# A change to a kernel

A Trainium2 kernel in raw Bass. Each change is traced through the code before it is run; then its result is given, and at the end why.

## The inputs

From the reference program:

~~~python
kernel_name = 'mk_early_fusion_d4_tok_img1024_r4_9e746f'
~~~

The reference program's inputs, by name, type and shape:

~~~text
x: float32 [16, 3, 96, 96]
txt: float32 [16, 77, 256]
L0_tok_W1: float32 [768, 256]
L0_tok_b1: float32 [256]
L0_tok_W2: float32 [256, 256]
L0_tok_b2: float32 [256]
L0_attn_W_dt: float32 [256, 256]
L0_attn_b_dt: float32 [256]
L0_attn_W_B: float32 [16, 256]
L0_attn_W_C: float32 [16, 256]
L0_attn_D_param: float32 [256]
L0_attn_A_log: float32 [256, 16]
L0_attn_gamma: float32 [256]
L0_attn_beta: float32 [256]
L0_ffn_gate_w: float32 [15, 256]
L0_ffn_fc1_w: float32 [15, 512, 256]
L0_ffn_fc1_b: float32 [15, 512]
L0_ffn_geglu_mult: float32 [15, 256]
L0_ffn_fc2_w: float32 [15, 256, 256]
L0_ffn_fc2_b: float32 [15, 256]
L0_ffn_s_fc1_w: float32 [1024, 256]
L0_ffn_s_fc1_b: float32 [1024]
L0_ffn_s_geglu_mult: float32 [512]
L0_ffn_s_fc2_w: float32 [256, 512]
L0_ffn_s_fc2_b: float32 [256]
L1_attn_W_f: float32 [768, 256]
L1_attn_b_f: float32 [768]
L1_attn_W_down: float32 [256, 384]
L1_ffn_W_fc: float32 [1024, 256]
L1_ffn_ln_w: float32 [1024]
L1_ffn_ln_b: float32 [1024]
L1_ffn_W_proj: float32 [256, 1024]
L2_attn_W_theta: float32 [64, 256]
L2_attn_W_phi: float32 [64, 256]
L2_attn_W_g: float32 [256, 256]
L2_ffn_w_gate: float32 [1024, 256]
L2_ffn_w_up: float32 [1024, 256]
L2_ffn_w_down: float32 [256, 1024]
L3_attn_params: float32 [16, 136]
L3_attn_Wv: float32 [256, 256]
L3_attn_bv: float32 [256]
L3_attn_Wo: float32 [256, 256]
L3_attn_bo: float32 [256]
L3_ffn_w_router: float32 [256, 8]
L3_ffn_w1: float32 [8, 256, 1024]
L3_ffn_b1: float32 [8, 1024]
L3_ffn_w2: float32 [8, 1024, 256]
L3_ffn_b2: float32 [8, 256]
~~~

## The kernel

This version passes the check below. Parts that the changes do not touch are left out, as marked.

~~~python
import numpy as np
import concourse.bass as bass
from concourse import mybir
from contextlib import ExitStack
F32 = mybir.dt.float32
F16 = mybir.dt.float16
I32 = mybir.dt.int32
U32 = mybir.dt.uint32
ALU = mybir.AluOpType
ACT = mybir.ActivationFunctionType
AX = mybir.AxisListType
NB = 16
L = 113
LP = 36
D = 256
KC = D // 128
GB = 4
NG = NB // GB
GT = GB * L
T = NB * L
WS = 64.0
ROWS = ((0, 112), (112, 1))
EPS = 1e-5
# ... lines 24 to 29 left out
class Chain:
    def __init__(self, eng, sem, base=0):
        self.eng, self.sem, self.base, self.n = eng, sem, base, 0
    def step(self, ins):
        ins.then_inc(self.sem, 1)
        self.n += 1
        self.eng.wait_ge(self.sem, self.base + self.n)
class Stage:
    available, resting = [], []
    def __init__(self, nc, name):
        self.nc, self.name, self.ctx, self.sems = nc, name, ExitStack(), []
    def __enter__(self):
        return self
    def sb(self, name, shape, dt=F32):
        return self.ctx.enter_context(self.nc.sbuf_tensor(f"{self.name}_{name}", shape, dt))
    def ps(self, name, shape, dt=F32):
        return self.ctx.enter_context(self.nc.psum_tensor(f"{self.name}_{name}", shape, dt))
    def sem(self, name):
        number = Stage.available.pop(0)
        self.sems.append(self.nc.alloc_semaphore(f"{self.name}_{name}", number))
        return self.sems[-1]
# ... lines 51 to 60 left out
def split_weights(st, core, loads, again=()):
# ... lines 62 to 66 left out
    hi_done = st.sem("weights_hi")
# ... lines 68 to 83 left out
    def __init__(self, nc):
        self.nc, self.ctx = nc, ExitStack()
    def sb(self, name, shape, dt=F32):
        return self.ctx.enter_context(self.nc.sbuf_tensor(name, shape, dt, side="right"))
# ... lines 88 to 90 left out
    def __init__(self, st, tag, loads):
        self.loads = loads
        self.buf = [st.sb(f"{tag}_{load[0]}_f32", list(load[1].shape)) for load in loads]
        self.landed = [st.sem(f"{tag}_{load[0]}_landed") for load in loads]
        self.hi_done = st.sem(f"{tag}_hi")
# ... lines 96 to 98 left out
    def high(self, act, n):
        act.wait_ge(self.landed[n], 16)
        act.activation(self.loads[n][2], self.buf[n][:], ACT.Copy, scale=WS).then_inc(self.hi_done, 1)
    def low(self, dve, n):
        dve.wait_ge(self.hi_done, n + 1)
        dve.scalar_tensor_tensor(self.loads[n][3], self.buf[n][:], WS, self.loads[n][2], ALU.mult, ALU.subtract)
# ... lines 105 to 130 left out
        dram, out, scale = self.mats[i]
# ... lines 132 to 138 left out
        cols = slice(h * n, (h + 1) * n)
# ... lines 140 to 153 left out
    FC = 4
    def __init__(self, early):
        FC = self.FC
        self.s1_hi, self.s1_lo = (early.sb(f"shared_{n}", [128, KC, 2 * FC * 128], F16) for n in ("s1_hi", "s1_lo"))
        self.s2_hi, self.s2_lo = (early.sb(f"shared_{n}", [128, FC, D], F16) for n in ("s2_hi", "s2_lo"))
        self.b1 = early.sb("shared_b1", [128, 2 * FC])
        self.b2_hi, self.b2_lo = early.sb("shared_b2_hi", [1, D], F16), early.sb("shared_b2_lo", [1, D], F16)
class GruWeights:
    EC = 3
    def __init__(self, early):
        EC = self.EC
        self.wf_hi, self.wf_lo = (early.sb(f"gru_{n}", [128, KC, 2 * EC * 128], F16) for n in ("wf_hi", "wf_lo"))
        self.wd_hi, self.wd_lo = (early.sb(f"gru_{n}", [128, EC, D], F16) for n in ("wd_hi", "wd_lo"))
        self.bf, self.nbf = early.sb("gru_bf", [128, 2 * EC]), early.sb("gru_nbf", [128, 2 * EC])
class GeluWeights:
    FC, HF = 8, 1024
    def __init__(self, early):
        self.wq, self.wp = early.sb("bg_wq", [128, KC, self.HF], F16), early.sb("bg_wp", [128, self.FC, D], F16)
        self.scales = early.sb("bg_scales", [128, 2])
        self.lnw, self.lnb = early.sb("bg_lnw", [128, self.FC]), early.sb("bg_lnb", [128, self.FC])
class LinearWeights:
    Z = 64
    def __init__(self, early):
        self.wt_hi, self.wt_lo = (early.sb(f"la_{n}", [128, KC, self.Z], F16) for n in ("wt_hi", "wt_lo"))
        self.wg_hi, self.wg_lo = (early.sb(f"la_{n}", [128, KC, self.Z + D], F16) for n in ("wg_hi", "wg_lo"))
class GluWeights:
    FC, HF = 8, 1024
    def __init__(self, early):
        self.wg, self.wu = (early.sb(f"glu_{n}", [128, KC, self.HF], F16) for n in ("wg", "wu"))
        self.wd = early.sb("glu_wd", [128, self.FC, D], F16)
        self.scales = early.sb("glu_scales", [128, 3])
# ... lines 185 to 198 left out
        self.d, self.w, self.g, FC = d, w, g, w.FC
# ... lines 200 to 204 left out
        self.bg = Ternary(st, "bg", [(d["w_fc"], flat(g.wq), g.scales[:, 0:1]), (d["w_proj"], flat(g.wp), g.scales[:, 1:2])],
                          lambda dve, out, tot, inv: dve.tensor_scalar(out, tot, inv, 1e-6, ALU.mult, ALU.add), 1)
# ... lines 207 to 263 left out
        self.d, self.gru = d, gru
# ... lines 265 to 286 left out
    def __init__(self, st, d, glu, mha):
        self.mha = mha
        self.glu = Ternary(st, "glu", [(d["w_gate"], flat(glu.wg), glu.scales[:, 0:1]),
                                       (d["w_up"], flat(glu.wu), glu.scales[:, 1:2]),
                                       (d["w_dn"], flat(glu.wd), glu.scales[:, 2:3])],
                           lambda dve, out, tot, inv: dve.tensor_scalar(out, tot, inv, 1e-5, ALU.mult, ALU.max), 3)
        self.row, self.heads = st.sb("row", [128, 1], I32), st.sb("heads", [128, mha.H], F16)
        self.numbered, self.masks, self.made = st.sem("numbered"), st.sem("row_masks"), st.sem("spread_made")
# ... lines 295 to 298 left out
        mha, MS = self.mha, 64.0
        pool.iota(self.row[:], pattern=[[0, 1]], base=0, channel_multiplier=1).then_inc(self.numbered, 1)
        self.glu.set_ones(pool)
        ch = Chain(pool, self.made)
        ch.step(pool.memset(self.heads[:], 0.0))
        for half in range(8):
# ... lines 305 to 312 left out
        mha = self.mha
# ... lines 314 to 359 left out
        b1 = st.sb("b1", [128, KC])
# ... lines 361 to 414 left out
                def step(at):
                    copy_tokens(at)
                    mw.low(dve, at)
# ... lines 418 to 444 left out
        six = st.sb("six", [L, NB, 6])
        s, dd, sd = st.sb("s", [L, NB]), st.sb("dd", [L, NB]), st.sb("sd", [L, NB])
        var = st.sb("var", [L, NB])
        counted, chain_sem = st.sem("counted"), st.sem("chain")
        var_ready, sd_ready = st.sem("var_ready"), st.sem("sd_ready")
# ... lines 450 to 466 left out
    me, m2e, mo, m2o = six[:, :, 1], six[:, :, 2], six[:, :, 4], six[:, :, 5]
# ... lines 468 to 473 left out
def stage_features(nc, core, name, src, affine=None, full=None, rows=None):
    with Stage(nc, name) as st:
        xr = [st.sb(f"xr{u}", [L, GB, D]) for u in range(2)]
        tp = [[st.ps(f"tp{u}{c}", [128, 512]) for c in range(KC)] for u in range(2)]
        normed, tp_ready, hi_done = st.sem("normed"), st.sem("tp_ready"), st.sem("hi_done")
# ... lines 479 to 485 left out
        with nc.Block() as block:
# ... lines 487 to 538 left out
            if rows is not None:
                @block.gpsimd
                def _(pool):
                    for i in range(NG // 2):
                        for u in range(2):
                            pool.wait_ge(row_hi, i * 2 + (u + 1))
                            pool.tensor_tensor(parts[u][:, :, 1, :], xr[u][:], parts[u][:, :, 0, :],
                                               ALU.subtract).then_inc(row_lo, 1)
                @block.sync
                def _(sp):
                    table = rows.rearrange("(g b t) n -> g t b n", b=GB, t=L)
                    with sp.Fori(0, NG // 2) as i:
                        for u in range(2):
                            sp.wait_ge(row_lo, i * 2 + (u + 1))
                            group = table[bass.ds(i * 2 + u, 1)].rearrange("a t b n -> (a t) b n")
                            split = parts[u][:].rearrange("p b a n -> p b (a n)").bitcast(F32)
                            for r, n in ROWS:
# ... lines 556 to 561 stand in the diff
        six = st.sb("six", [L, NB, 6])
        s, dd, sd, var = (st.sb(n, [L, NB]) for n in ("s", "dd", "sd", "var"))
        prod = [st.sb(f"prod{j}", [L, GB // 2, D]) for j in range(2)]
        landed, normed, counted = st.sem("skip_landed"), st.sem("normed"), st.sem("counted")
        chain_sem, pool_mul, pool_add = st.sem("chain"), st.sem("pool_mul"), st.sem("pool_add")
        var_ready, sd_ready = st.sem("var_ready"), st.sem("sd_ready")
        with nc.Block() as block:
# ... lines 569 to 572 left out
            def _(dve):
                for b in range(NB):
                    dve.tensor_scalar(core.xn[:, b, :], core.h[:, b, :], core.mean[:, b:b + 1], core.rstd[:, b:b + 1],
                                      ALU.subtract, ALU.mult).then_inc(normed, 1)
# ... lines 577 to 604 left out
def need(eng, sem, value):
    if not isinstance(value, int) or value > 0:
        eng.wait_ge(sem, value)
# ... lines 608 to 613 left out
        row, low = st.sb("row", [128, 1], I32), st.sb("low", [128, 1])
# ... lines 615 to 717 left out
    R = 4
    UN = KC * NS
    with Stage(nc, "scan") as st:
        bx, hs, ch = ([st.sb(f"{n}{r}", [128, GT]) for r in range(R)] for n in ("bx", "hs", "ch"))
        ct, yt = ([st.sb(f"{n}{r}", [128, GT]) for r in range(2)] for n in ("ct", "yt"))
        pb, py = ([st.ps(f"{n}{j}", [128, 512]) for j in range(2)] for n in ("pb", "py"))
# ... lines 724 to 763 left out
                def turn(q, c):
                    pe.wait_ge(y_out, q * KC + (c + 1))
                    need(pe, added, q * KC + c)
                    for j in range(GB):
                        last = pe.transpose(pt[0:L, j, :], yt[c][:, j * L:(j + 1) * L], core.ident[:])
                    last.then_inc(turned, 1)
# ... lines 770 to 840 left out
    def __init__(self, i, c, n=4):
        self.i, self.c, self.n, self.j = i, c, n, i * n + c
# ... lines 843 to 853 left out
class Moe:
    def __init__(self, name, experts, picks, in_chunks, hid_chunks, gelu, mult, norm):
        self.name, self.E, self.K, self.NF, self.FH = name, experts, picks, in_chunks, hid_chunks
        self.gelu, self.mult, self.norm = gelu, mult, norm
        self.blocks = (picks * T + 127 * experts) // 128
        self.blocks += 1 - self.blocks % 2
        self.words = -(-self.blocks // PACK)
        self.halves = 2 if KC * in_chunks * 128 > 1024 else 1
        self.steps = experts * self.halves
    def buffers(self, nc, ctx, weights):
        def sb(name, shape, dt, ctx=ctx):
            return ctx.enter_context(nc.sbuf_tensor(f"{self.name}_{name}", shape, dt))
        self.b1 = sb("b1", [128, self.E, self.NF], F32)
# ... lines 867 to 873 left out
        self.rows = nc.dram_tensor(f"{self.name}_rows", [T, D], F32, kind="Internal").ap()
# ... lines 875 to 888 left out
        self.landed, self.hi_done, self.lo_done = ([st.sem(f"w_{n}{p}") for p in range(depth)]
                                                   for n in ("landed", "hi", "lo"))
# ... lines 891 to 917 left out
    def high(self, act, at):
        b, uses = at.of(self.depth)
        act.wait_ge(self.landed[b], uses * 16 + 16)
        for dst, src, g in self.parts(at, self.w1h, self.w2h):
            ins = act.activation(dst, src.rearrange("p (a n) -> p a n", a=1), ACT.Copy if g is None
                                 else ACT.Identity, scale=WS if g is None else g)
        ins.then_inc(self.hi_done[b], 1)
# ... lines 925 to 940 left out
    def low(self, dve, at):
        b, uses = at.of(self.depth)
        dve.wait_ge(self.hi_done[b], uses + 1)
        for (dst, src, g), (hi, _, _) in zip(self.parts(at, self.w1l, self.w2l),
                                             self.parts(at, self.w1h, self.w2h)):
            ins = dve.scalar_tensor_tensor(dst, src.rearrange("p (a n) -> p a n", a=1),
                                           WS if g is None else g, hi, ALU.mult, ALU.subtract)
        ins.then_inc(self.lo_done[b], 1)
# ... lines 949 to 982 left out
        chain_sem, places = st.sem("chain"), st.sem("places")
# ... lines 984 to 1156 left out
def stage_experts(nc, core, m, prepare=None):
    N, NF, FH = m.blocks, m.NF, m.FH
    with Stage(nc, m.name + "x") as st:
        two, three, four = range(2), range(3), range(4)
# ... lines 1161 to 1163 left out
        b1 = [st.sb(f"b1{p}", [128, 1, NF]) for p in two]
        gate = [st.sb(f"gate{p}", [128, FH, 128]) for p in two] if m.gelu else None
        act32 = [st.sb(f"a{p}", [128, FH, 128]) for p in two]
        a_hi, a_lo = ([st.sb(f"{n}{r}", [128, FH, 128], F16) for r in three] for n in ("ah", "al"))
# ... lines 1168 to 1170 left out
        py = [st.ps(f"py{p}", [128, 512]) for p in two]
        idx_ready, gathered, turned = ([st.sem(f"{n}{p}") for p in four] for n in ("idx_ready", "gathered", "turned"))
        xb_ready, h_ready, b1_ready, gate_ready, a_ready, hi_ready, lo_ready, y_ready, y_out, stored = (
            [st.sem(f"{n}{p}") for p in two] for n in (
                "xb_ready", "h_ready", "b1_ready", "gate_ready", "a_ready", "hi_ready", "lo_ready", "y_ready",
                "y_out", "stored"))
# ... lines 1177 to 1197 left out
                def step(at):
                    gather(at + 3)
                    bias(at)
# ... lines 1201 to 1323 left out
                def low(n):
                    p, r = n % 2, n % 3
                    dve.wait_ge(a_ready[p], n // 2 + 1)
                    dve.wait_ge(hi_ready[p], n // 2 + 1)
                    if n >= 3:
                        dve.wait_ge(y_ready[(n - 3) % 2], (n - 3) // 2 + 1)
                    dve.tensor_tensor(a_lo[r][:], act32[p][:], a_hi[r][:], ALU.subtract).then_inc(lo_ready[p], 1)
# ... lines 1331 to 1360 left out
class Combine:
    def __init__(self, st, m):
        self.m = m
# ... lines 1364 to 1372 stand in the diff
            for k in range(m.K):
# ... lines 1374 to 1388 left out
def stage_combine(nc, core, m, out):
    with Stage(nc, m.name + "c") as st:
        combine = Combine(st, m)
        stored = st.sem("stored")
        rows = out.rearrange("b t d -> t b d")
        with nc.Block() as block:
            @block.sync
            def _(sp):
                for q in range(NG):
                    sp.wait_ge(combine.added, (q + 1) * GB)
# ... lines 1399 to 1406 left out
            def _(dve):
                for b in range(NB):
                    combine.add(dve, core, b // GB, b % GB)
def stage_shared(nc, core, d, m, w, middle):
    FC = w.FC
# ... lines 1412 to 1421 stand in the diff
            "x_ready", "g_ready", "gated", "a_ready", "hi_ready", "lo_ready"))
        o_ready, o_free = ([st.sem(f"{n}{p}") for p in two] for n in ("o_ready", "o_free"))
        combine = Combine(st, m)
        with nc.Block() as block:
            @block.sync
            def _(sp):
# ... lines 1428 to 1451 stand in the diff
                        tok = slice(j * L, (j + 1) * L)
                        for f in range(FC):
                            mm3(pe, po[p][:], a_hi[q % 2][:, f, tok], a_lo[q % 2][:, f, tok], s2_hi[:, f, :],
                                s2_lo[:, f, :], f == 0, False)
                        pe.matmul(po[p][:], core.ones16[0:1, 0:L], b2_hi[:], start=False, stop=False)
                        pe.matmul(po[p][:], core.ones16[0:1, 0:L], b2_lo[:], start=False,
                                  stop=True).then_inc(o_ready[p], 1)
# ... lines 1459 to 1466 stand in the diff
                    n = q * FC + f
                    act.wait_ge(a_ready, n + 1)
                    if f == 0 and q >= 2:
                        act.wait_ge(o_ready[0], (q - 1) * 2)
                        act.wait_ge(o_ready[1], (q - 1) * 2)
                    act.activation(a_hi[q % 2][:, f, :], a32[n % R][:], ACT.Copy).then_inc(hi_ready, 1)
                for q in range(NG):
                    for f in range(FC):
                        n = q * FC + f
# ... lines 1476 to 1487 stand in the diff
                    n = q * FC + f
                    dve.wait_ge(hi_ready, n + 1)
# ... lines 1490 to 1502 stand in the diff
                        dve.wait_ge(x_ready, n + 1)
# ... lines 1504 to 1518 stand in the diff
    with Stage(nc, "gru") as st:
# ... lines 1520 to 1525 stand in the diff
        pk, px = ([st.ps(f"{n}{p}", [128, 512]) for p in two] for n in ("pk", "px"))
        po = [st.ps(f"po{p}", [L, D]) for p in two]
        edges = st.sem("edges")
        k_ready, x_ready, sig_ready, sum_ready, drive_ready, scanned, hi_ready, lo_ready = (
            st.sem(n) for n in ("k_ready", "x_ready", "sig_ready", "sum_ready", "drive_ready", "scanned",
                                "hi_ready", "lo_ready"))
        o_ready, o_free = ([st.sem(f"{n}{p}") for p in two] for n in ("o_ready", "o_free"))
        N = NG * EC
        unit = lambda n: divmod(n, EC)
        groups = lambda t: t.rearrange("p (b t) -> p b t", t=L)
        with nc.Block() as block:
# ... lines 1537 to 1539 left out
            @block.gpsimd
            def _(pool):
# ... lines 1542 to 1548 stand in the diff
                    pe.wait_ge(lo_ready, q * EC + EC)
                    for j in tiles:
                        p2 = j % 2
                        need(pe, o_free[p2], q * 2 + j // 2)
                        for k in range(EC):
                            last = mm3(pe, po[p2][:], h_hi[q % 2][:, k, j, 1:LS], h_lo[q % 2][:, k, j, 1:LS],
                                       wd_hi[:, k, :], wd_lo[:, k, :], k == 0, k == EC - 1)
                        last.then_inc(o_ready[p2], 1)
                for n in range(N):
# ... lines 1558 to 1561 left out
                    for out, ee, sem in ((pk[p], e, k_ready), (px[p], EC + e, x_ready)):
                        for k in range(KC):
                            last = mm3(pe, out[:, 0:GT], wf_hi[:, k, ee * 128:(ee + 1) * 128],
                                       wf_lo[:, k, ee * 128:(ee + 1) * 128], core.xt_hi[:, k, cols],
                                       core.xt_lo[:, k, cols], k == 0, k == KC - 1)
# ... lines 1567 to 1574 stand in the diff
                def gates(n):
                    e, p = n % EC, n % 2
                    act.wait_ge(k_ready, n + 1)
                    need(act, scanned, n - 1)
                    act.activation(keep[p][:, :, 1:LS], groups(pk[p][:, 0:GT]), ACT.Sigmoid, bias=nbf[:, e:e + 1],
                                   scale=-1.0 / WS)
                    act.activation(zg[p][:], pk[p][:, 0:GT], ACT.Sigmoid, bias=bf[:, e:e + 1], scale=1.0 / WS)
                    act.wait_ge(x_ready, n + 1)
                    act.activation(sx[p][:], px[p][:, 0:GT], ACT.Sigmoid, bias=bf[:, EC + e:EC + e + 1],
                                   scale=1.0 / WS)
                    act.activation(rx[p][:], px[p][:, 0:GT], ACT.Relu, bias=bf[:, EC + e:EC + e + 1],
                                   scale=1.0 / WS).then_inc(sig_ready, 1)
                def round_state(n):
                    q, e = unit(n)
                    act.wait_ge(scanned, n + 1)
                    if e == 0:
                        need(act, o_ready[0], q * 2 - 2)
                        need(act, o_ready[1], q * 2 - 2)
                    act.activation(h_hi[q % 2][:, e, :, :], hs[n % 2][:], ACT.Copy).then_inc(hi_ready, 1)
                gates(0)
# ... lines 1595 to 1601 stand in the diff
                def scan(n):
                    p = n % 2
# ... lines 1604 to 1613 left out
                def split(n):
                    q, e = unit(n)
                    dve.wait_ge(hi_ready, n + 1)
                    dve.tensor_tensor(h_lo[q % 2][:, e, :, :], hs[n % 2][:], h_hi[q % 2][:, e, :, :],
                                      ALU.subtract).then_inc(lo_ready, 1)
                def add(q, tiles):
                    for j in tiles:
                        p2, b = j % 2, q * GB + j
# ... lines 1622 to 1627 stand in the diff
                    if q and e == 2:
# ... lines 1629 to 1643 stand in the diff
    with Stage(nc, "bgm") as st:
        two = range(2)
        g = [st.sb(f"g{p}", [L, HF]) for p in two]
        gn = [st.sb(f"gn{p}", [L, GB, HF]) for p in two]
        six, mv, rs = st.sb("six", [L, 2, 6]), st.sb("mv", [L, 2]), st.sb("rs", [L, 1])
        half = st.sb("half", [L, 1])
        full = [st.sb(f"full{p}", [128, GT]) for p in two]
# ... lines 1651 to 1666 stand in the diff
                        hidden(q, u, j)
# ... lines 1668 to 1683 stand in the diff
                    p = j % 2
                    need(pe, gelu_done, q * GB + (j - 1))
                    tok = bass.ds(q * GT + j * L, L)
# ... lines 1687 to 1694 left out
                def features(q, u, f):
                    if f == 0:
                        pe.wait_ge(normed, q * GB + GB)
                    need(pe, full_ready, q * FC + (f - 1))
                    for j in range(GB):
                        last = pe.transpose(pt[f % 2][:, j * L:(j + 1) * L], gn[u][:, j, f * 128:(f + 1) * 128],
# ... lines 1701 to 1716 stand in the diff
                    p = j % 2
                    act.wait_ge(h_ready, q * GB + (j + 1))
                    need(act, normed, q * GB + (j - 1))
# ... lines 1720 to 1734 stand in the diff
                    p, n = j % 2, q * GB + j
                    if j == 0:
# ... lines 1737 to 1740 left out
                    dve.bn_stats(six[:, 1, :], g[p][:, 512:1024]).then_inc(stats, 1)
                    wait_alone(dve, core, stats, n + 1)
                    dve.bn_aggr(mv[:], six[:].rearrange("p a n -> p (a n)")).then_inc(aggr, 1)
                    dve.wait_ge(aggr, n + 1)
                    dve.tensor_scalar(mv[:, 1:2], mv[:, 1:2], EPS, None, ALU.add).then_inc(eps_added, 1)
                def normalize(q, u, j):
                    n = q * GB + j
                    dve.wait_ge(pow_ready, n + 1)
                    dve.tensor_scalar(gn[u][:, j, :], g[j % 2][:], mv[:, 0:1], rs[:],
                                      ALU.subtract, ALU.mult).then_inc(normed, 1)
                    dve.wait_ge(normed, n + 1)
                def features(q, u, f):
                    dve.wait_ge(hi_ready, q * FC + (f + 1))
# ... lines 1754 to 1763 stand in the diff
                        if 0 < q <= NG:
                            features(q - 1, 1 - q % 2, j * 2)
                        if q < NG:
# ... lines 1767 to 1774 stand in the diff
    with Stage(nc, "la") as st:
        wt_hi, wt_lo, wg_hi, wg_lo = w.wt_hi, w.wt_lo, w.wg_hi, w.wg_lo
        th_hi, th_lo = (st.sb(n, [Z, GT], F16) for n in ("th_hi", "th_lo"))
        two = range(2)
# ... lines 1779 to 1781 left out
        ppg, pm, po = ([st.ps(f"{n}{p}", [s, 512]) for p in two] for n, s in (("ppg", L), ("pm", Z), ("po", L)))
        th_ready, th_high, th_split = st.sem("th_ready"), st.sem("th_high"), st.sem("th_split")
        g_ready, g_high, g_split, m_ready, m_high, m_split, o_ready, o_free = (
# ... lines 1785 to 1843 left out
                def add(q, j):
                    p = j % 2
                    dve.wait_ge(o_ready[p], q * 2 + (j // 2 + 1))
                    b = bass.ds(q * GB + j, 1)
                    dve.tensor_tensor(core.h[:, b, :], po[p][:, 0:D].unsqueeze(1), core.h[:, b, :],
                                      ALU.add).then_inc(o_free[p], 1)
# ... lines 1850 to 1866 left out
    FC, HF = 8, 1024
# ... lines 1868 to 1877 left out
            normed, chain_sem, rounded, t_ready = (st.sem(n) for n in ("normed", "chain", "rounded", "t_ready"))
# ... lines 1879 to 1929 left out
            pg, pu = ([st.ps(f"{n}{p}", [L, 512]) for p in two] for n in ("pg", "pu"))
            pt = [st.ps(f"pt{p}", [128, FC, 128], F16) for p in two]
            po = [st.ps(f"po{p}", [L, D]) for p in two]
            g_ready, silu_done, gu_done = st.sem("g_ready"), st.sem("silu_done"), st.sem("gu_done")
            chain_sem, quant = st.sem("chain"), st.sem("quant")
# ... lines 1935 to 1965 left out
                    def step(at):
                        halves(at.j + 1)
                        turn(at)
                        down(at + -1)
# ... lines 1970 to 2026 left out
                    def add(at):
                        (p, before), b = at.of(2), bass.ds(at.j, 1)
                        dve.wait_ge(o_ready[p], before + 1)
                        dve.scalar_tensor_tensor(core.h[:, b, :], po[p][:].unsqueeze(1), dq[p][:], core.h[:, b, :],
                                                 ALU.mult, ALU.add).then_inc(o_free[p], 1)
# ... lines 2032 to 2038 left out
def stage_attention(nc, core, d, m, w):
    H, HD = 16, 16
    HG = 4
    MS = 64.0
# ... lines 2043 to 2046 left out
        two = range(2)
# ... lines 2048 to 2050 left out
        unit = st.sb("unit", [L, 2, 48], F16)
# ... lines 2052 to 2302 left out
                def add(j):
                    dve.wait_ge(out_ready, j + 1)
                    b = bass.ds(j, 1)
                    dve.scalar_tensor_tensor(core.h[:, b, :], pvo[:, 1, :].unsqueeze(1), 1.0 / WS, core.h[:, b, :],
                                             ALU.mult, ALU.add).then_inc(h_added, 1)
# ... lines 2308 to 2342 left out
        sb = lambda n, s, dt=F32: ctx.enter_context(nc.sbuf_tensor(f"ssm_{n}", s, dt))
# ... lines 2344 to 2355 left out
def program(nc, d, out):
    Stage.available, Stage.resting = list(nc.free_semaphores), []
    with ExitStack() as ctx:
        core = Core()
        def sb(name, shape, dt=F32):
            return ctx.enter_context(nc.sbuf_tensor(name, shape, dt))
        core.h = sb("h", [L, NB, D])
        core.xt_hi, core.xt_lo = sb("xt_hi", [128, KC, T], F16), sb("xt_lo", [128, KC, T], F16)
        core.ident, core.ident16 = sb("ident", [128, 128]), sb("ident16", [128, 128], F16)
        core.ones16, core.eps = sb("ones16", [128, 128], F16), sb("eps", [128, 1])
        core.mean, core.rstd = sb("mean", [L, NB]), sb("rstd", [L, NB])
        core.gate = nc.alloc_semaphore("gate", Stage.available.pop(0))
        stage_constants(nc, core)
        moe0, moe3 = Moe("m0", 15, 3, 4, 2, True, True, True), Moe("m3", 8, 1, 8, 8, False, False, False)
        with ExitStack() as first:
# ... lines 2371 to 2379 left out
            mha = AttentionWeights(w_mha)
            gru, gelu, linear = GruWeights(w_mid), GeluWeights(w_mid), LinearWeights(w_mid)
            shared = SharedWeights(w_shared)
            stage_experts(nc, core, moe0, lambda st: PrepareShared(st, d, shared, gelu))
            weights.close()
# ... lines 2385 to 2396 stand in the diff
        w_mid.free()
        with ExitStack() as last:
            moe3.buffers(nc, last, last)
            stage_norm_stats(nc, core, "mhas", core.h)
            stage_features(nc, core, "mhaf", core.h)
# ... lines 2402 to 2424 left out
    rows, cols = np.tril_indices(HD)
# ... lines 2426 to 2431 left out
        for half in range(2):
# ... lines 2433 to 2493 left out
~~~

## The check

Each version is built for the chip and then run in the instruction-level simulator with its race detector on. The run must end, and the outputs must be finite and agree with the reference within bounds. A version can fail by a data race, a semaphore race, a deadlock, NaN or inf, wrong values, a read of memory that it has not written, or a refusal by the build. The simulator fills memory that was never written with NaN and refuses most reads of bytes that still belong to an earlier tile.

## Change 1, to the kernel above

~~~diff
--- before.py
+++ after.py
@@ -556,6 +556,69 @@
                                 sp.dma_start(group[r:r + n], split[r:r + n]).then_inc(stored[u], 16)
                     for u in range(2):
                         sp.wait_ge(stored[u], 16 * len(ROWS) * (NG // 2))
+class NextFeatures:
+    def __init__(self, st, core, banks):
+        self.core, self.banks = core, banks
+        self.six = st.sb("nx_six", [L, NB, 6])
+        self.s, self.dd, self.var, self.nmean, self.rstd, self.shift, self.half = (
+            st.sb(f"nx_{n}", [L, NB]) for n in ("s", "dd", "var", "nmean", "rstd", "shift", "half"))
+        self.xr = [st.sb(f"nx_xr{u}", [L, GB, D]) for u in range(2)]
+        self.tp = [st.ps(f"nx_tp{u}", [128, 512]) for u in range(banks)]
+        self.half_set, self.counted, self.chain, self.var_ready, self.raised, self.rstd_ready = (
+            st.sem(f"nx_{n}") for n in ("half_set", "counted", "chain", "var_ready", "raised", "rstd_ready"))
+        self.normed, self.turned, self.hi_done, self.lo_done = (
+            st.sem(f"nx_{n}") for n in ("normed", "turned", "hi_done", "lo_done"))
+    def begin(self, pool):
+        pool.memset(self.half[:], -0.5).then_inc(self.half_set, 1)
+    def stats(self, dve, b):
+        dve.bn_stats(self.six[:, b, :], self.core.h[:, b, :]).then_inc(self.counted, 1)
+    def moments(self, dve, q):
+        g = slice(q * GB, (q + 1) * GB)
+        me, m2e, mo, m2o = (self.six[:, g, i] for i in (1, 2, 4, 5))
+        s, dd, var, nmean = (t[:, g] for t in (self.s, self.dd, self.var, self.nmean))
+        dve.wait_ge(self.counted, (q + 1) * GB)
+        ch = Chain(dve, self.chain, q * 5)
+        dve.tensor_tensor(s, me, mo, ALU.add)
+        ch.step(dve.tensor_tensor(dd, me, mo, ALU.subtract))
+        dve.tensor_scalar(nmean, s, -0.5, None, ALU.mult)
+        ch.step(dve.tensor_tensor(dd, dd, dd, ALU.mult))
+        ch.step(dve.scalar_tensor_tensor(var, dd, D / 4.0, m2e, ALU.mult, ALU.add))
+        ch.step(dve.tensor_tensor(var, var, m2o, ALU.add))
+        dve.tensor_scalar(var, var, 1.0 / D, EPS, ALU.mult, ALU.add).then_inc(self.var_ready, 1)
+    def scale(self, pool, q):
+        g = slice(q * GB, (q + 1) * GB)
+        if q == 0:
+            pool.wait_ge(self.half_set, 1)
+        pool.wait_ge(self.var_ready, q + 1)
+        pool.tensor_tensor(self.rstd[:, g], self.var[:, g], self.half[:, g], ALU.pow).then_inc(self.raised, 1)
+        pool.wait_ge(self.raised, q + 1)
+        pool.tensor_tensor(self.shift[:, g], self.nmean[:, g], self.rstd[:, g], ALU.mult).then_inc(self.rstd_ready, 1)
+    def normalise(self, act, q):
+        act.wait_ge(self.rstd_ready, q + 1)
+        need(act, self.turned, (q - 1) * KC)
+        for j in range(GB):
+            b = q * GB + j
+            act.activation(self.xr[q % 2][:, j, :], self.core.h[:, b, :], ACT.Identity, bias=self.shift[:, b:b + 1],
+                           scale=self.rstd[:, b:b + 1]).then_inc(self.normed, 1)
+    def turn(self, pe, q, c):
+        n = q * KC + c
+        pe.wait_ge(self.normed, (q + 1) * GB)
+        need(pe, self.lo_done, n + 1 - self.banks)
+        for j in range(GB):
+            last = pe.transpose(self.tp[n % self.banks][:, j * L:(j + 1) * L], self.xr[q % 2][:, j, c * 128:(c + 1) * 128],
+                                self.core.ident[0:L, 0:L])
+        last.then_inc(self.turned, 1)
+    def high(self, act, q, c):
+        n = q * KC + c
+        act.wait_ge(self.turned, n + 1)
+        act.activation(self.core.xt_hi[:, c, q * GT:(q + 1) * GT], self.tp[n % self.banks][:, 0:GT],
+                       ACT.Copy).then_inc(self.hi_done, 1)
+    def low(self, dve, q, c):
+        n = q * KC + c
+        cols = slice(q * GT, (q + 1) * GT)
+        dve.wait_ge(self.hi_done, n + 1)
+        dve.tensor_tensor(self.core.xt_lo[:, c, cols], self.tp[n % self.banks][:, 0:GT], self.core.xt_hi[:, c, cols],
+                          ALU.subtract).then_inc(self.lo_done, 1)
 def stage_norm_twice(nc, core, d_row):
     with Stage(nc, "twice") as st:
         skip = st.sb("skip", [L, D])
@@ -1364,9 +1427,9 @@
         self.got = [[st.sb(f"got{j}{k}", [128, D]) for k in range(m.K)] for j in range(GB)]
         self.gathered = [st.sem(f"gathered{j}") for j in range(GB)]
         self.added, self.picks_added = st.sem("added"), st.sem("picks_added")
-    def gather(self, pool, core):
+    def gather(self, pool, core, batches=range(NB)):
         m = self.m
-        for b in range(NB):
+        for b in batches:
             j = b % GB
             if b >= GB:
                 wait_alone(pool, core, self.added, b - GB + 1)
@@ -1412,10 +1475,11 @@
     with Stage(nc, "shared") as st:
         s1_hi, s1_lo, s2_hi, s2_lo, b1, b2_hi, b2_lo = w.s1_hi, w.s1_lo, w.s2_hi, w.s2_lo, w.b1, w.b2_hi, w.b2_lo
         middle = middle(st)
-        two, R = range(2), 3
+        two, R, RP = range(2), 3, 2
+        nx = NextFeatures(st, core, 2)
         gate, a32 = ([st.sb(f"{n}{r}", [128, GT]) for r in range(R)] for n in ("gate", "a32"))
         a_hi, a_lo = ([st.sb(f"{n}{p}", [128, FC, GT], F16) for p in two] for n in ("a_hi", "a_lo"))
-        px, pg = ([st.ps(f"{n}{r}", [128, 512]) for r in range(R)] for n in ("px", "pg"))
+        px, pg = ([st.ps(f"{n}{r}", [128, 512]) for r in range(RP)] for n in ("px", "pg"))
         po = [st.ps(f"po{p}", [L, D]) for p in two]
         assert FC == GB
         x_ready, g_ready, gated, a_ready, hi_ready, lo_ready = (st.sem(n) for n in (
@@ -1428,24 +1492,28 @@
                 middle.on_sync(sp)
             @block.gpsimd
             def _(pool):
-                combine.gather(pool, core)
+                nx.begin(pool)
+                combine.gather(pool, core, range(3 * GB))
+                nx.scale(pool, 0)
+                combine.gather(pool, core, range(3 * GB, NB))
+                for q in range(1, NG):
+                    nx.scale(pool, q)
             @block.tensor
             def _(pe):
                 def features(q):
                     cols = slice(q * GT, (q + 1) * GT)
                     for f in range(FC):
                         n = q * FC + f
-                        if n >= R:
-                            pe.wait_ge(a_ready, n - R + 1)
-                        for out, ff, sem in ((pg[n % R], FC + f, g_ready), (px[n % R], f, x_ready)):
+                        need(pe, a_ready, n - RP + 1)
+                        for out, ff, sem in ((pg[n % RP], FC + f, g_ready), (px[n % RP], f, x_ready)):
                             for k in range(KC):
                                 last = mm3(pe, out[:, 0:GT], s1_hi[:, k, ff * 128:(ff + 1) * 128],
                                            s1_lo[:, k, ff * 128:(ff + 1) * 128], core.xt_hi[:, k, cols],
                                            core.xt_lo[:, k, cols], k == 0, k == KC - 1)
                             last.then_inc(sem, 1)
-                def outputs(q):
+                def outputs(q, tiles=range(GB)):
                     pe.wait_ge(lo_ready, q * FC + FC)
-                    for j in range(GB):
+                    for j in tiles:
                         p = j % 2
                         if q or j >= 2:
                             pe.wait_ge(o_free[p], q * 2 + j // 2)
@@ -1459,8 +1527,16 @@
                 features(0)
                 for q in range(1, NG):
                     features(q)
+                    if q >= 2:
+                        for c in range(KC):
+                            nx.turn(pe, q - 2, c)
                     outputs(q - 1)
-                outputs(NG - 1)
+                outputs(NG - 1, (0, 1))
+                for c in range(KC):
+                    nx.turn(pe, NG - 2, c)
+                outputs(NG - 1, (2, 3))
+                for c in range(KC):
+                    nx.turn(pe, NG - 1, c)
             @block.scalar
             def _(act):
                 def high(q, f):
@@ -1476,12 +1552,21 @@
                         act.wait_ge(g_ready, n + 1)
                         if n >= R:
                             act.wait_ge(a_ready, n - R + 1)
-                        act.activation(gate[n % R][:], pg[n % R][:, 0:GT], ACT.Gelu, bias=b1[:, FC + f:FC + f + 1],
+                        act.activation(gate[n % R][:], pg[n % RP][:, 0:GT], ACT.Gelu, bias=b1[:, FC + f:FC + f + 1],
                                        scale=1.0 / WS).then_inc(gated, 1)
                         if f:
                             high(q, f - 1)
                         middle.on_scalar(act, n)
+                        if q >= 2 and f == 2:
+                            nx.normalise(act, q - 2)
                     high(q, FC - 1)
+                    if q >= 2:
+                        for c in range(KC):
+                            nx.high(act, q - 2, c)
+                for q in (NG - 2, NG - 1):
+                    nx.normalise(act, q)
+                    for c in range(KC):
+                        nx.high(act, q, c)
             @block.vector
             def _(dve):
                 def low(q, f):
@@ -1490,13 +1575,18 @@
                     dve.tensor_tensor(a_lo[q % 2][:, f, :], a32[n % R][:], a_hi[q % 2][:, f, :],
                                       ALU.subtract).then_inc(lo_ready, 1)
                     combine.add(dve, core, q, f)
-                def add(q):
-                    for j in range(GB):
+                def add(q, tiles=range(GB)):
+                    for j in tiles:
                         p, b = j % 2, q * GB + j
                         dve.wait_ge(combine.added, b + 1)
                         dve.wait_ge(o_ready[p], q * 2 + (j // 2 + 1))
                         dve.scalar_tensor_tensor(core.h[:, b, :], po[p][:], 1.0 / (WS * WS), core.h[:, b, :],
                                                  ALU.mult, ALU.add).then_inc(o_free[p], 1)
+                def measure(q):
+                    for j in range(GB):
+                        dve.wait_ge(o_free[j % 2], q * 2 + j // 2 + 1)
+                        nx.stats(dve, q * GB + j)
+                    nx.moments(dve, q)
                 for q in range(NG):
                     for f in range(FC):
                         n = q * FC + f
@@ -1504,15 +1594,26 @@
                         dve.wait_ge(gated, n + 1)
                         if n >= R:
                             dve.wait_ge(lo_ready, n - R + 1)
-                        dve.scalar_tensor_tensor(a32[n % R][:], px[n % R][:, 0:GT], b1[:, f:f + 1], gate[n % R][:],
+                        dve.scalar_tensor_tensor(a32[n % R][:], px[n % RP][:, 0:GT], b1[:, f:f + 1], gate[n % R][:],
                                                  ALU.add, ALU.mult).then_inc(a_ready, 1)
                         if f:
                             low(q, f - 1)
                         middle.on_vector(dve, n)
                     low(q, FC - 1)
+                    if q >= 2:
+                        for c in range(KC):
+                            nx.low(dve, q - 2, c)
                     if q:
                         add(q - 1)
-                add(NG - 1)
+                        measure(q - 1)
+                for j in range(GB):
+                    add(NG - 1, (j,))
+                    if j == 1:
+                        for c in range(KC):
+                            nx.low(dve, NG - 2, c)
+                measure(NG - 1)
+                for c in range(KC):
+                    nx.low(dve, NG - 1, c)
 def stage_gru(nc, core, d, w, late):
     EC = w.EC
     LS = L + 1
@@ -1520,6 +1621,7 @@
         wf_hi, wf_lo, wd_hi, wd_lo, bf, nbf = w.wf_hi, w.wf_lo, w.wd_hi, w.wd_lo, w.bf, w.nbf
         late = late(st)
         two = range(2)
+        nx = NextFeatures(st, core, 1)
         keep, drive, hs = ([st.sb(f"{n}{p}", [128, GB, LS]) for p in two] for n in ("keep", "drive", "hs"))
         zg, sx, rx = ([st.sb(f"{n}{p}", [128, GT]) for p in two] for n in ("zg", "sx", "rx"))
         h_hi, h_lo = ([st.sb(f"{n}{p}", [128, EC, GB, LS], F16) for p in two] for n in ("h_hi", "h_lo"))
@@ -1542,7 +1644,10 @@
                 for p in two:
                     pool.memset(keep[p][:, :, 0:1], 0.0).then_inc(edges, 1)
                     pool.memset(drive[p][:, :, 0:1], 0.5).then_inc(edges, 1)
+                nx.begin(pool)
                 late.on_pool(pool)
+                for q in range(NG):
+                    nx.scale(pool, q)
             @block.tensor
             def _(pe):
                 def outputs(q, tiles):
@@ -1567,8 +1672,15 @@
                         last.then_inc(sem, 1)
                     if q and e:
                         outputs(q - 1, (0, 1) if e == 1 else (2, 3))
+                    if q >= 2 and e:
+                        nx.turn(pe, q - 2, e - 1)
                     late.on_tensor(pe, n)
-                outputs(NG - 1, (0, 1, 2, 3))
+                outputs(NG - 1, (0, 1))
+                for c in range(KC):
+                    nx.turn(pe, NG - 2, c)
+                outputs(NG - 1, (2, 3))
+                for c in range(KC):
+                    nx.turn(pe, NG - 1, c)
             @block.scalar
             def _(act):
                 act.wait_ge(edges, 4)
@@ -1595,7 +1707,19 @@
                 for n in range(1, N):
                     gates(n)
                     round_state(n - 1)
+                    q, e = unit(n)
+                    if q >= 2 and e == 0:
+                        nx.normalise(act, q - 2)
+                    if q >= 2 and e == 2:
+                        nx.high(act, q - 2, 0)
+                    if q >= 3 and e == 0:
+                        nx.high(act, q - 3, 1)
                 round_state(N - 1)
+                nx.high(act, NG - 3, 1)
+                for q in (NG - 2, NG - 1):
+                    nx.normalise(act, q)
+                    for c in range(KC):
+                        nx.high(act, q, c)
             @block.vector
             def _(dve):
                 dve.wait_ge(edges, 4)
@@ -1622,6 +1746,11 @@
                         dve.wait_ge(o_ready[p2], q * 2 + (j // 2 + 1))
                         dve.scalar_tensor_tensor(core.h[:, b, :], po[p2][:], 1.0 / WS, core.h[:, b, :],
                                                  ALU.mult, ALU.add).then_inc(o_free[p2], 1)
+                def measure(q):
+                    for j in range(GB):
+                        dve.wait_ge(o_free[j % 2], q * 2 + j // 2 + 1)
+                        nx.stats(dve, q * GB + j)
+                    nx.moments(dve, q)
                 for n in range(N):
                     q, e = unit(n)
                     p = n % 2
@@ -1629,15 +1758,28 @@
                         add(q - 1, (0, 1))
                     if q >= 2 and e == 0:
                         add(q - 2, (2, 3))
+                        measure(q - 2)
                     dve.wait_ge(sig_ready, n + 1)
                     dve.scalar_tensor_tensor(rx[p][:], sx[p][:], 0.5, rx[p][:], ALU.min, ALU.add).then_inc(sum_ready, 1)
                     scan(n)
                     if n:
                         split(n - 1)
+                    if q >= 2 and e == 2:
+                        nx.low(dve, q - 2, 0)
+                    if q >= 3 and e == 0:
+                        nx.low(dve, q - 3, 1)
                     late.on_vector(dve, n)
                 split(N - 1)
+                nx.low(dve, NG - 3, 1)
                 add(NG - 2, (2, 3))
-                add(NG - 1, (0, 1, 2, 3))
+                measure(NG - 2)
+                add(NG - 1, (0, 1))
+                for c in range(KC):
+                    nx.low(dve, NG - 2, c)
+                add(NG - 1, (2, 3))
+                measure(NG - 1)
+                for c in range(KC):
+                    nx.low(dve, NG - 1, c)
 def stage_bit_gelu(nc, core, d, w):
     FC, HF = 8, 1024
     wq, wp, lnw, lnb = w.wq, w.wp, w.lnw, w.lnb
@@ -1651,16 +1793,17 @@
         a_hi, a_lo = ([st.sb(f"{n}{p}", [128, FC, GT], F16) for p in two] for n in ("a_hi", "a_lo"))
         ph = [st.ps(f"ph{p}", [L, HF]) for p in two]
         pt = [st.ps(f"pt{p}", [128, 512]) for p in two]
-        po = [st.ps(f"po{p}", [L, D]) for p in two]
+        po = st.ps("po", [L, D])
+        nx = NextFeatures(st, core, 1)
         pow_ready, half_made = st.sem("pow_ready"), st.sem("half_made")
         h_ready, gelu_done, stats, aggr, normed = (st.sem(n) for n in (
             "h_ready", "gelu_done", "stats", "aggr", "normed"))
         eps_added = st.sem("eps_added")
         t_ready, hi_ready, full_ready, lo_ready = (st.sem(n) for n in (
             "t_ready", "hi_ready", "full_ready", "lo_ready"))
-        o_ready, o_free = ([st.sem(f"{n}{p}") for p in two] for n in ("o_ready", "o_free"))
-        def pipeline(hidden, features, outputs):
-            for q in range(NG + 2):
+        o_ready, o_free = st.sem("o_ready"), st.sem("o_free")
+        def pipeline(hidden, features, outputs, following):
+            for q in range(NG + 3):
                 u = q % 2
                 for j in range(GB):
                     if q < NG:
@@ -1668,16 +1811,23 @@
                     if 0 < q <= NG:
                         for f in range(j * FC // GB, (j + 1) * FC // GB):
                             features(q - 1, 1 - u, f)
-                    if q >= 2:
+                    if 2 <= q < NG + 2:
                         outputs(q - 2, u, j)
+                    if q >= 3:
+                        following(q - 3, j)
         with nc.Block() as block:
             @block.gpsimd
             def _(pool):
                 pool.memset(half[:], -0.5).then_inc(half_made, 1)
+                nx.begin(pool)
                 pool.wait_ge(half_made, 1)
-                with pool.Fori(0, NB) as b:
+                for b in range(NB):
                     pool.wait_ge(eps_added, b + 1)
                     pool.tensor_tensor(rs[:], mv[:, 1:2], half[:], ALU.pow).then_inc(pow_ready, 1)
+                    if b == NB - GB:
+                        nx.scale(pool, 0)
+                for q in range(1, NG):
+                    nx.scale(pool, q)
             @block.tensor
             def _(pe):
                 def hidden(q, u, j):
@@ -1701,16 +1851,17 @@
                                             core.ident[0:L, 0:L])
                     last.then_inc(t_ready, 1)
                 def outputs(q, u, j):
-                    p = j % 2
                     pe.wait_ge(lo_ready, q * FC + FC)
-                    need(pe, o_free[p], q * 2 + j // 2)
+                    need(pe, o_free, q * GB + j)
                     tok = slice(j * L, (j + 1) * L)
                     for f in range(FC):
-                        pe.matmul(po[p][:], a_hi[u][:, f, tok], wp[:, f, :], start=f == 0, stop=False)
-                        last = pe.matmul(po[p][:], a_lo[u][:, f, tok], wp[:, f, :], start=False,
-                                         stop=f == FC - 1)
-                    last.then_inc(o_ready[p], 1)
-                pipeline(hidden, features, outputs)
+                        pe.matmul(po[:], a_hi[u][:, f, tok], wp[:, f, :], start=f == 0, stop=False)
+                        last = pe.matmul(po[:], a_lo[u][:, f, tok], wp[:, f, :], start=False, stop=f == FC - 1)
+                    last.then_inc(o_ready, 1)
+                def following(q, j):
+                    if j >= 2:
+                        nx.turn(pe, q, j - 2)
+                pipeline(hidden, features, outputs, following)
             @block.scalar
             def _(act):
                 def hidden(q, u, j):
@@ -1720,15 +1871,19 @@
                     act.activation(g[p][:], ph[p][:], ACT.Gelu).then_inc(gelu_done, 1)
                 def features(q, u, f):
                     if f == 0:
-                        need(act, o_ready[0], q * 2 - 2)
-                        need(act, o_ready[1], q * 2 - 2)
+                        need(act, o_ready, (q - 1) * GB)
                     act.wait_ge(t_ready, q * FC + (f + 1))
                     need(act, lo_ready, q * FC + (f - 1))
                     act.activation(full[f % 2][:], pt[f % 2][:, 0:GT], ACT.Identity, bias=lnb[:, f:f + 1],
                                    scale=lnw[:, f:f + 1]).then_inc(full_ready, 1)
                     act.wait_ge(full_ready, q * FC + (f + 1))
                     act.activation(a_hi[u][:, f, :], full[f % 2][:], ACT.Copy).then_inc(hi_ready, 1)
-                pipeline(hidden, features, lambda q, u, j: None)
+                def following(q, j):
+                    if j == 1:
+                        nx.normalise(act, q)
+                    if j >= 2:
+                        nx.high(act, q, j - 2)
+                pipeline(hidden, features, lambda q, u, j: None, following)
             @block.vector
             def _(dve):
                 def hidden(q, u, j):
@@ -1754,10 +1909,18 @@
                     dve.tensor_tensor(a_lo[u][:, f, :], full[f % 2][:], a_hi[u][:, f, :],
                                       ALU.subtract).then_inc(lo_ready, 1)
                 def outputs(q, u, j):
-                    p, b = j % 2, q * GB + j
-                    dve.wait_ge(o_ready[p], q * 2 + (j // 2 + 1))
-                    dve.tensor_tensor(core.h[:, b, :], po[p][:], core.h[:, b, :], ALU.add).then_inc(o_free[p], 1)
-                for q in range(NG + 2):
+                    b = q * GB + j
+                    dve.wait_ge(o_ready, b + 1)
+                    dve.tensor_tensor(core.h[:, b, :], po[:], core.h[:, b, :], ALU.add).then_inc(o_free, 1)
+                def following(q, j):
+                    if j == 0:
+                        dve.wait_ge(o_free, (q + 1) * GB)
+                        for i in range(GB):
+                            nx.stats(dve, q * GB + i)
+                        nx.moments(dve, q)
+                    if j >= 2:
+                        nx.low(dve, q, j - 2)
+                for q in range(NG + 3):
                     for j in range(GB):
                         if q < NG:
                             hidden(q, q % 2, j)
@@ -1767,8 +1930,10 @@
                             normalize(q, q % 2, j)
                         if 0 < q <= NG:
                             features(q - 1, 1 - q % 2, j * 2 + 1)
-                        if q >= 2:
+                        if 2 <= q < NG + 2:
                             outputs(q - 2, q % 2, j)
+                        if q >= 3:
+                            following(q - 3, j)
 def stage_linear_attention(nc, core, d, w):
     Z = 64
     W2 = Z + D
@@ -2385,12 +2550,9 @@
             stage_shared(nc, core, d, moe0, shared, lambda st: PrepareMiddle(st, d, gru, linear, mha))
         w_shared.free()
         glu = GluWeights(w_glu)
-        for tag, stage in (("gru", lambda: stage_gru(nc, core, d, gru, lambda st: PrepareLate(st, d, glu, mha))),
-                           ("bg", lambda: stage_bit_gelu(nc, core, d, gelu)),
-                           ("la", lambda: stage_linear_attention(nc, core, d, linear))):
-            stage_norm_stats(nc, core, tag + "s", core.h)
-            stage_features(nc, core, tag + "f", core.h)
-            stage()
+        stage_gru(nc, core, d, gru, lambda st: PrepareLate(st, d, glu, mha))
+        stage_bit_gelu(nc, core, d, gelu)
+        stage_linear_attention(nc, core, d, linear)
         stage_norm_stats(nc, core, "glus", core.h)
         stage_bit_glu(nc, core, d, glu)
         w_glu.free()
~~~

### Trace

1. Hunks in order.
 - New class `NextFeatures`: statistics, scale, normalise, turn, high, low; SBUF `nx_six`, seven `[L, NB]` tiles, `nx_xr` x2; PSUM `nx_tp`; ten semaphores.
 - `Combine.gather` takes `batches`.
 - `stage_shared`: `RP = 2` rings for `px`/`pg`, `nx` with 2 banks, pool scales, split `outputs`, turns, normalise/high, `measure`, lows.
 - `stage_gru`: `nx` with 1 bank, same calls interleaved by `e`.
 - `stage_bit_gelu`: one `po`, scalar `o_ready`/`o_free`, pipeline of `NG + 3`, `following`, the pool `Fori` unrolled.
 - `program`: the norm and feature stages before gru, bg and la are removed.

2. PSUM banks. Shared: `nx_tp` 2, `px` 2, `pg` 2, `po` 2, which is 8 when each tensor takes a bank. Bit gelu: `ph` is `[L, 1024]` fp32, 4096 bytes, 2 banks each, so 4; `pt` 2, `po` 1, `nx_tp` 1, total 8. Gru: `pk` 2, `px` 2, `po` 2, `nx_tp` 1, total 7 plus whatever `late` takes, whose lines are left out. The visible counts fit.

3. SBUF. `nx` adds 384 + 7·64 + 2·4096 = 9024 bytes per partition. The stage totals depend on lines left out, so no total can be formed.

4. Ring of `px`/`pg` in shared. `need(pe, a_ready, n - RP + 1)`: n=2 waits for 1, and the `a32` write of n=0 is the last reader of `px[0]`. The gelu read of `pg[0]` precedes it through `gated`. `gate` and `a32` keep R=3 with their old waits. n=15 waits for 14, slot 1, last used by n=13. Closed.

5. Is `xt_hi` overwritten while still needed? `nx.high(act, q-2, c)` waits `turned`, incremented by a transpose that PE issues after `features(q)`, itself after `features(q-2)`. The Trainium skill (TensorE page) states that MATMULs start and complete in program order, so the old columns have been read. `xt_lo` follows through `hi_done`. Closed.

6. Ring of `xr`: `need(act, self.turned, (q - 1) * KC)`. q=2 waits for 2, both turns of group 0, the last readers of `xr[0]`. Ring of `tp` with 2 banks: n=2 waits `lo_done` ≥ 1, which follows hi and lo of n=0. With 1 bank, n=1 waits for 1. Both rings close.

7. Pool operands: `pow` reads `var` and `half`, both SBUF. `half_set` is waited for at q=0. `raised` orders `rstd` before `shift`. No PSUM operand on this engine. Legal.

8. `moments` on DVE, the semaphore counts. `Chain.step` does `ins.then_inc(self.sem, 1)`, `self.n += 1`, then `self.eng.wait_ge(self.sem, self.base + self.n)`. The base is `Chain(dve, self.chain, q * 5)`. How many steps does one call make? The lines are:
 - `dve.tensor_tensor(s, me, mo, ALU.add)`: no step.
 - `ch.step(... dd, me, mo, subtract)`: step 1.
 - `dve.tensor_scalar(nmean, s, ...)`: no step.
 - `ch.step(... dd, dd, dd, mult)`: step 2.
 - `ch.step(... var, dd, D / 4.0, m2e ...)`: step 3.
 - `ch.step(... var, var, m2o, add)`: step 4.
 - the last `tensor_scalar` increments `var_ready`, a different semaphore.
 So a call adds 4 to `chain`, while the base advances by 5.

9. By hand, q=0: base 0, waits 1, 2, 3, 4, value ends at 4. q=1: base 5, the first step raises `chain` to 5 and then waits for 5 + 1 = 6. Is there another incrementer? `self.chain` is `nx_chain`, named only in `moments`; `counted`, `raised` and the rest are separate numbers. A base of `q * 5` would only stay right with five steps. DVE is the engine that would make the next increment and it is standing at the wait. Nothing raises 5 to 6.

10. Is q=1 reached in shared? At loop q=1 DVE runs `add(0)`, `measure(0)`. `measure(0)` waits `o_free[0]` ≥ 1, `o_free[1]` ≥ 1, then 2 and 2, all raised by `add(0)`; `counted` ≥ 4 after four `bn_stats`. The call passes. At loop q=2, DVE needs `nx.low(dve, 0, c)`, waiting `hi_done` 1 and 2. Chain back: ACT `high(0, c)` waits `turned`; PE `turn(0, c)` comes after `features(2)` and waits `normed` ≥ 4; ACT normalises after the gelu of f=2 in q=2, waiting `rstd_ready` ≥ 1; pool `scale(0)` comes after gathers of batches 0 to 11.

11. Those gathers of batch b wait `added` ≥ b - 3, so batch 11 waits for 8, met by `combine.add(q=1, f=3)`, which DVE issues before loop q=2. So `scale(0)` runs, and `features(2)` needs `a_ready` up to 10, which DVE issues in loop q=2 before the lows. Could that order stall? ACT normalising at q=2, f=2 depends on nothing later than DVE's q=1 work. Then DVE passes the lows and reaches `add(1)`, `measure(1)`. `add(1)` waits for `outputs(1)`, issued by PE after the turns. This also completes, and `moments(1)` begins. Its first step hangs as in step 9.

12. The rest, briefly. Gru and bit gelu build the same `moments`, and never start. In bit gelu `need(pe, o_free, q * GB + j)` with one `po` is consistent, and `need(act, o_ready, (q - 1) * GB)` covers `a_hi[u]` of group q-2. No earlier fault appears in the printed lines.

13. Weighing: no race or bad read was found before this point, and banks fit. The DVE self-wait on `nx_chain` ≥ 6 with value 5 is met on every schedule in `stage_shared`, the first stage using the class. PE, ACT and pool then starve as well. The forecast is a deadlock, whether the build or the simulator reports it.

Verdict before the run: it deadlocks (chance of passing: 2 in 100).

### Result

The version deadlocked.

~~~text
DeadlockException: Deadlock detected!
simulate(): machine quiescent with 51 timeline(s) still parked — deadlock:
  core 0 I-11491: parked on SemWait { wait: SyncWait { sync_type: semaphore, id: 126, ant_name: Some("shared_nx_var_ready"), wait_mode: sem_ge_imm, wait_value: Some(2), wait_reg: None }, receive_overhead_ns: 35 }
  core 0 I-11815: parked on SemWait { wait: SyncWait { sync_type: semaphore, id: 136, ant_name: Some("shared_a_ready"), wait_mode: sem_ge_imm, wait_value: Some(13), wait_reg: None }, receive_overhead_ns: 29 }
[cut]
~~~

## Trying a fix

Steps 8 and 9 hold: the base `q * 5` outruns four steps. DVE stands in group 1's `moments`, so `scale(pool, 1)` parks on `shared_nx_var_ready` at 2, and `shared_a_ready` stays at 12, under the awaited 13. The cut part names no chain wait.

~~~diff
--- before.py
+++ after.py
@@ -578,5 +578,5 @@
         s, dd, var, nmean = (t[:, g] for t in (self.s, self.dd, self.var, self.nmean))
         dve.wait_ge(self.counted, (q + 1) * GB)
-        ch = Chain(dve, self.chain, q * 5)
+        ch = Chain(dve, self.chain, q * 4)
         dve.tensor_tensor(s, me, mo, ALU.add)
         ch.step(dve.tensor_tensor(dd, me, mo, ALU.subtract))
~~~

The waits become 4q + 1 to 4q + 4, exactly the values that the four steps produce, in all three stages that share `moments`. No tile, bank or semaphore is added. The printed interleavings of gru and bit gelu close when followed by hand: each `nx_tp` bank is freed before its next turn. The remaining risk is a race or stall in those stages, or in left-out lines, which the first hang kept from running. Chance of passing: 85 in 100.

The patched version passed the check.

The run confirms the one-line patch: the check passes, so the multiplier was the fault and no later one stops the three stages there; the patched version was not run on a chip. That the cut part names no chain wait cannot be checked: only the two printed lines, which name `shared_nx_var_ready` and `shared_a_ready`, are shown. The patch cures the fault and gives up nothing of the change, neither an overlap nor a stage. `moments` is shared, so no other printed place needs mending.

## Why change 1 failed

The rule is in the code: `Chain.step` raises its semaphore by 1 and waits for `self.base + self.n`, so each new chain's base must equal the increments already made on that semaphore. Before the change these lines did not exist: `program` called `stage_norm_stats` ahead of gru, bg and la. The wait cannot be met on a chip either, so a run there would hang (not run).

The trace in hindsight. The forecast was right, and steps 8 and 9 decided it. Step 11 is false in "depends on nothing later than DVE's q=1 work": before normalising, ACT runs `high(2, 1)`, n=9, which waits for `a_ready` ≥ 10, raised by DVE in loop q=2. That increment is issued before the lows, so the order still does not stall. The patched version settles the SBUF total that step 3 could not form and the `late` banks of step 2, both resting on left-out lines; each fits. It also bears out that the interleaving traced in steps 10 and 11 does not stall.

To carry over. When a chain of self-waits is re-created on one semaphore for each group, count the calls that really increment it and compare that count with the multiplier of the base. Test the second group, because the first has base 0 with any multiplier.
